# A change to a kernel

A Trainium2 kernel in raw Bass. Each change is traced through the code before it is run; then its result is given, and at the end why.

## The inputs

From the reference program:

~~~python
kernel_name = 'mk_flamingo_gated_d1_seqx_r4_56dd21'
~~~

The reference program's inputs, by name, type and shape:

~~~text
x: float32 [4, 512, 256]
ctx_768: float32 [4, 1601, 192]
g_xattn: float32 [1]
g_ffn: float32 [1]
L0_xattn_Wq: float32 [256, 256]
L0_xattn_bq: float32 [256]
L0_xattn_Wk: float32 [192, 256]
L0_xattn_bk: float32 [256]
L0_xattn_Wv: float32 [192, 256]
L0_xattn_bv: float32 [256]
L0_xattn_W1: float32 [256, 512]
L0_xattn_b1: float32 [512]
L0_xattn_W2: float32 [512, 256]
L0_xattn_b2: float32 [256]
L0_ffn_Wg_s: float32 [512, 256]
L0_ffn_Wu_s: float32 [512, 256]
L0_ffn_Wd_s: float32 [256, 512]
L0_ffn_Wg: float32 [8, 512, 256]
L0_ffn_Wu: float32 [8, 512, 256]
L0_ffn_Wd: float32 [8, 256, 512]
L0_ffn_Wr: float32 [8, 256]
L0_ffn_rb: float32 [8]
~~~

## The kernel

This version passes the check below. Parts that the changes do not touch are left out, as marked.

~~~python
from contextlib import ExitStack
import numpy as np
import concourse.bass as bass
from concourse import mybir
ALU = mybir.AluOpType
ACT = mybir.ActivationFunctionType
AX = mybir.AxisListType
F32 = mybir.dt.float32
F32R = mybir.dt.float32r
I32 = mybir.dt.int32
U32 = mybir.dt.uint32
P = 128
B, N, D = 4, 512, 256
M, C = 1601, 192
H, HD = 16, 16
F1 = 512
E = 8
DMA_RING = 4096
EPS = 1e-5
SCALE = HD ** -0.5
NT = N // P
TT = B * NT
MT = (M + P - 1) // P
MP = 1604
KCUT = (0, 402, 804, 1204, MP)
VJOBS = (MT + 1) // 2
UNITS = B * H // 4
F2 = 512
FK = F2 // P
PARTS = 4 * (N + MP)
# ... lines 31 to 48 stand in the diff
LEAD = 3
NR = 3
NSP = 2
SFULL = 512
STAIL = 68
SJOBS = 26
ROWS = 64
VW = HD + 1
def tile_of(i):
    if i < EARLY:
        return i
    return i - NBLK if i >= EARLY + NBLK else None
# ... lines 61 to 78 left out
def schedule():
    def scores(u):
        begun = [(p, t, 0) for p in range(2) for t in range(NT)] if u == 0 else []
# ... lines 82 to 132 left out
    parts = [k[6:7], k[7:8], q[1:2]] + [[("V", 0, g, i)] for g in range(VJOBS) for i in range(min(2, MT - 2 * g))]
# ... lines 134 to 141 left out
    last = ([("SUM", UNITS - 1), ("OT", b, 0), ("OT", b, 1)] + [("W1", b, f) for f in range(F1 // P)] +
            [("W2", b, 0), ("W2", b, 1)])
    return first, early, [(m // MT, m % MT, chunks[m], others[m]) for m in range(UNITS * MT)], last
def build(nc, I, O):
    with ExitStack() as whole:
        def kept(name, shape):
            return whole.enter_context(nc.sbuf_tensor(name, shape, F32))
        x1 = kept("x1", [P, TT, D])
        stats, mv = kept("stats", [P, TT, 6]), kept("mv", [P, TT, 2])
        veps, power, rstd = kept("veps", [P, TT]), kept("power", [P, TT]), kept("rstd", [P, TT])
        tg = kept("tg", [P, 2])
        ident = kept("ident", [P, P])
        rows_dram = nc.dram_tensor("rows", (B * N, D), F32).ap()
        picked_dram = nc.dram_tensor("picked", (SLOTS + NBLK * P, D), F32).ap()
        with nc.sbuf_tensor("c0_lo", [P, MP], F32R) as c0_lo:
            pass
        cold = kept("cold", [P, 2 * MP])
        wgu_s = cold[:, 0:4 * F2].rearrange("p (k n) -> p k n", k=2)
# ... lines 160 to 162 left out
        with nc.sbuf_tensor("up_hi", [P, E, 2, F2], F32R) as up_hi:
            pass
        with ExitStack() as layer:
            halves = Halves(nc, layer)
        with ExitStack() as layer:
            lists = Lists(nc, layer)
        kept("under", [P, UNDER])
        with nc.sbuf_tensor("front", [P, PARTS - TT * D], F32):
            with nc.sbuf_tensor("gate_hi", [P, E, 2, F2], F32R) as gate_hi:
                pass
        parts = kept("parts", [P, PARTS])
# ... lines 174 to 182 stand in the diff
            return layer.enter_context(nc.sbuf_tensor(name, shape, dt))
        self.wq = sb("wq", [P, 2, D])
        with nc.sbuf_tensor("w_rest", [P, 4 * D], F32R) as rest:
            self.w_rest = rest
        self.w_kv = sb("w_kv", [P, 4 * D])
# ... lines 188 to 190 left out
class Lists:
    def __init__(self, nc, layer):
        def sb(name, shape, dt=F32):
            return layer.enter_context(nc.sbuf_tensor(name, shape, dt))
# ... lines 195 to 209 left out
        self.lane_i, self.lane = sb("lane_i", [P, 2, TT], I32), sb("lane", [P, 2, TT])
        self.first_row = sb("first_row", [P, 2, TT])
        self.col_i, self.col = sb("col_i", [P, P], I32), sb("col", [P, P])
# ... lines 213 to 216 left out
def load_expert(sp, I, e, gu, down, done):
    for k in range(2):
        rows = slice(k * P, (k + 1) * P)
        sp.dma_start(gu[:, k, 0:F2], I["WgT"][e, rows, :]).then_inc(done, 16)
        sp.dma_start(gu[:, k, F2:2 * F2], I["WuT"][e, rows, :]).then_inc(done, 16)
    sp.dma_start(down, I["WdT"][e].rearrange("(k p) n -> p k n", p=P)).then_inc(done, 16)
def rstd_on_pool(nc, pool, tiles, mv, veps, rstd, power, ready, at, done, before):
    n = tiles.stop - tiles.start
    pool.wait_ge(ready, at)
    nc.gpsimd.tensor_scalar(veps[:, tiles], mv[:, tiles, 1], EPS, None, ALU.add).then_inc(done, 1)
# ... lines 227 to 233 stand in the diff
                      if item[0] != "S" and (item[0] != "V" or item[3] == 0)]
    order = before + [job for _, _, _, jobs in steps for job in jobs] + last_jobs
    place = {job: n for n, job in enumerate(order)}
    pairs = [item for item in early if item[0] == "S"] + [pair for _, _, chunk, _ in steps for pair in chunk]
    pair_at = {pair: n for n, pair in enumerate(pairs)}
# ... lines 239 to 245 stand in the diff
        return ring_at[user] % NR
    def bank_owner(user):
        n = ring_at[user]
        return ring[n - NR] if n >= NR else None
    by_act = [job for job in order if job[0] in ("XT", "V", "OT", "W1")]
    by_dve = [job for job in order if job[0] not in ("XT", "V", "OT", "W1")]
    leading = [job for job in order if job[0] in ("Q", "K")]
    freed = {job: n + 1 for jobs in (by_act, by_dve) for n, job in enumerate(jobs)}
    hi_count = {job: n + 1 for n, job in enumerate(leading)}
    def count(job):
        return place[job] + 1
    with ExitStack() as ctx:
        def sb(name, shape, dt=F32):
            return ctx.enter_context(nc.sbuf_tensor(name, shape, dt))
        def sem(name):
            return ctx.enter_context(nc.semaphore(name))
        s_ps = ctx.enter_context(nc.psum_tensor("s_ps", [P, NSP, 2, 512], F32))
        ring_ps = ctx.enter_context(nc.psum_tensor("ring_ps", [P, NR, 512], F32))
        pv_ps = ctx.enter_context(nc.psum_tensor("pv_ps", [P, 512], F32))
        gates = sb("gates", [P, 2])
        wq = halves.wq
        wk0_lo, wv0_lo, wk1_lo, wv1_lo = (halves.w_rest[:, i * D:(i + 1) * D] for i in range(4))
        wk0, wv0, wk1, wv1 = (halves.w_kv[:, i * D:(i + 1) * D] for i in range(4))
        bq, bk, b1 = sb("bq", [P, 2]), sb("bk", [P, 2]), sb("b1", [P, F1 // P])
        b2 = sb("b2", [P, D])
# ... lines 271 to 295 left out
        x_loaded, w_loaded = [sem(f"x_loaded{b}") for b in range(B)], sem("w_loaded")
# ... lines 297 to 308 left out
        s_full, s_free = sem("s_full"), sem("s_free")
        job_full, free_act, free_dve = sem("job_full"), sem("free_act"), sem("free_dve")
# ... lines 311 to 316 left out
        ws_loaded = sem("ws_loaded")
# ... lines 318 to 327 left out
        def _(sp):
            def load_x(b):
                sp.dma_start(x1[:, b * NT:(b + 1) * NT, :],
                             I["x"][b].rearrange("(t p) d -> p t d", p=P)).then_inc(x_loaded[b], 16)
            def load_ctx(b):
                sp.wait_ge(job_full, count(("V", b - 1, VJOBS - 1)))
                for dst, r0, r1 in ((c0, 0, P), (c1[0:C - P], P, C), (c1[C - P:P], P, C)):
                    sp.dma_start(dst[:, 0:M], I["ctxT"][b, r0:r1, :]).then_inc(ctx_loaded, 16)
                    sp.dma_start(dst[:, M:MP], I["ctxT"][b, r0:r1, 2 * M - MP:M]).then_inc(ctx_loaded, 16)
            cut = KCUT[2]
            load_x(0)
            sp.dma_start(c0[:, 0:cut], I["ctxT"][0, 0:P, 0:cut]).then_inc(ctx_begun, 16)
            sp.dma_start(c1[0:C - P, 0:cut], I["ctxT"][0, P:C, 0:cut]).then_inc(ctx_begun, 16)
            for dst, r0, r1 in ((c0, 0, P), (c1, P, C)):
                sp.dma_start(dst[0:r1 - r0, cut:M], I["ctxT"][0, r0:r1, cut:M]).then_inc(ctx_loaded, 16)
                sp.dma_start(dst[0:r1 - r0, M:MP], I["ctxT"][0, r0:r1, 2 * M - MP:M]).then_inc(ctx_loaded, 16)
            def load_first_stacks():
                half = slice(0, KCUT[2])
                rest = slice(KCUT[2], MP)
                sp.wait_ge(free_dve, freed["K", 0, 0, 1])
# ... lines 348 to 350 left out
                sp.wait_ge(free_dve, freed["Q", 0, 0])
# ... lines 352 to 354 left out
                sp.wait_ge(free_dve, freed["K", 0, 0, 3])
# ... lines 356 to 358 left out
            def load_stacks(u):
                b, hg = divmod(u, 4)
                sp.wait_ge(free_dve, max(freed["K", b, hg // 2, 3], freed["Q", b, hg // 2]))
                if u >= NKB:
                    sp.wait_ge(st_full, 4 * MT * (u - NKB + 1))
                rows, dt = slice(64 * (hg % 2), 64 * (hg % 2) + 64), hg // 2
# ... lines 365 to 369 left out
            def load_rows(u):
                sp.wait_ge(free_dve, freed["MX", u])
# ... lines 372 to 393 left out
            for u in range(UNITS):
# ... lines 395 to 399 left out
                else:
                    sp.wait_ge(xn2_ready, NT * (B - 1))
                    sp.dma_start(rows_dram[0:LAST.start * P, :].rearrange("(t p) d -> p t d", p=P),
                                 xn2[:, 0:LAST.start, :]).then_inc(rows_stored, 16)
                if hg == 2 and b + 2 < B:
                    load_ctx(b + 2)
                if u == UNITS - 2:
                    sp.wait_ge(job_full, count(("V", B - 1, VJOBS - 1)))
                    load_expert(sp, I, E, wgu_s, wd_s, ws_loaded)
            sp.wait_ge(rows_stored, 16)
            sp.wait_ge(ws_loaded, 80)
        @block.gpsimd
        def _(pool):
            nc.gpsimd.memset(power[:], -0.5)
            nc.gpsimd.memset(ident[:], 0.0).then_inc(pool_ready, 1)
# ... lines 415 to 423 left out
            def normalise(b):
                pool.wait_ge(rstd_ready, 2 * (b + 1))
                pool.wait_ge(job_full, count(("XT", b - 1, 1)))
                for t in range(NT):
                    i = b * NT + t
                    nc.gpsimd.tensor_scalar(xn[:, t, :], x1[:, i, :], mv[:, i, 0:1], rstd[:, i:i + 1],
                                            ALU.subtract, ALU.mult).then_inc(xn_ready, 1)
            def add_bias(b):
                pool.wait_ge(xn_ready, NT * (b + 1))
                pool.wait_ge(var_ready, first_at[b])
                for i in range(b * NT, (b + 1) * NT):
                    nc.gpsimd.tensor_tensor(x1[:, i, :], x1[:, i, :], gb2[:], ALU.add).then_inc(biased, 1)
            def second_norm(b):
                tiles = range(b * NT, (b + 1) * NT)
# ... lines 438 to 496 left out
        def _(act):
# ... lines 498 to 509 left out
            def take(job):
# ... lines 511 to 520 left out
                elif kind == "K":
                    _, b, dt, q = job
                    act.wait_ge(job_full, count(job))
                    nc.scalar.activation(kc[:, dt, 0, KCUT[q]:KCUT[q + 1]], slot[:, 0:KCUT[q + 1] - KCUT[q]], ACT.Identity,
                                         bias=bk[:, dt:dt + 1]).then_inc(hi_ready, 1)
# ... lines 526 to 558 left out
            def exp(idx):
# ... lines 560 to 564 left out
                nc.scalar.activation(probs[0:w, m % NPB, h, :], ring_ps[0:w, bank(("st", idx)), :], ACT.Exp,
                                     scale=SCALE).then_inc(exp_done, 1)
# ... lines 567 to 582 left out
        def _(pe):
            def free_bank(user):
# ... lines 585 to 588 left out
                elif user in by_act:
                    pe.wait_ge(free_act, freed[user])
                else:
                    pe.wait_ge(free_dve, freed[user])
            def value_tile(slot, b, mt):
                w, i = key_rows(mt), mt % 2
                products = (((c0, wv0), (c1, wv1)) if b == 0 else
# ... lines 596 to 609 left out
            def do(job):
# ... lines 611 to 618 left out
                elif kind == "Q":
# ... lines 620 to 622 left out
                    pe.wait_ge(free_act, freed["XT", b, 1])
# ... lines 624 to 626 left out
                elif kind == "K":
                    _, b, dt, q = job
                    if b == 0:
# ... lines 630 to 632 left out
                        products = ((wk0, c0), (wk1, c1))
                    else:
                        pe.wait_ge(w_lo, 4)
                        pe.wait_ge(ctx_lo, 8 * (b - 1) + 2 * (q + 1))
                        products = ((wk0_hi, c0_hi), (wk0_lo, c0_hi), (wk0_hi, c0_lo),
# ... lines 638 to 653 left out
                elif kind == "OT":
                    _, b, dt = job
                    pe.wait_ge(free_dve, freed["SUM", 4 * b + 3])
# ... lines 657 to 666 left out
                elif kind == "LT":
                    b = job[1]
                    pe.wait_ge(free_dve, freed["XT2", b, 1])
# ... lines 670 to 672 left out
                elif kind == "LG":
                    pe.wait_ge(free_dve, freed["LT", job[1]])
# ... lines 675 to 677 left out
                elif kind == "W1":
                    _, b, f = job
                    pe.wait_ge(free_act, freed["OT", b, 1])
# ... lines 681 to 683 left out
                elif kind == "W2":
                    _, b, half = job
                    pe.wait_ge(free_act, freed["W1", b, F1 // P - 1])
# ... lines 687 to 692 left out
            def score(pair):
# ... lines 694 to 699 left out
                if n >= NSP:
                    pe.wait_ge(s_free, n - NSP + 1)
                for i in range(NT) if t == NT else (t,):
                    for j in range(2):
                        rows = slice(64 * j, 64 * j + ROWS - 1)
# ... lines 705 to 711 left out
            def st(idx):
# ... lines 713 to 718 left out
                rows = slice(64 * (h % 2), 64 * (h % 2) + ROWS)
                nc.tensor.matmul(ring_ps[0:w, bank(("st", idx)), :], kst[u % NKB][rows, h // 2, mt * P:mt * P + w],
                                 qst[u % NKB][rows, h // 2, :], start=True, stop=True).then_inc(st_full, 1)
            def pv(m):
# ... lines 723 to 726 left out
                if mt == 0:
                    pe.wait_ge(free_act, freed["V", b, VJOBS - 1])
# ... lines 729 to 746 left out
            pe.wait_ge(free_dve, freed["MX", 0])
            pe.wait_ge(free_act, freed["V", 0, VJOBS - 1])
            for u, mt, chunk, jobs in steps:
                at = 4 * (MT * u + mt)
                if at > 0:
                    st(at - 1)
                st(at)
# ... lines 754 to 770 stand in the diff
            def own(ins):
                parts[0] += 1
                ins.then_inc(dve_part, 1)
                dve.wait_ge(dve_part, parts[0])
# ... lines 775 to 784 left out
            def statistics(b, mt):
                if 1 <= mt <= NT:
                    dve.wait_ge(x_loaded[b], 16)
                    i = b * NT + mt - 1
                    nc.vector.bn_stats(stats[:, i, :], x1[:, i, :]).then_inc(stats_ready, 1)
# ... lines 790 to 796 left out
            def normalise():
                dve.wait_ge(rstd_ready, 2)
                for t in range(NT):
                    nc.vector.tensor_scalar(xn[:, t, :], x1[:, t, :], mv[:, t, 0:1], rstd[:, t:t + 1],
                                            ALU.subtract, ALU.mult).then_inc(xn_ready, 1)
            def second_statistics(b, mt):
                i = b * NT + mt - 1
                if 1 <= mt <= NT:
                    dve.wait_ge(free_dve, freed["W2", b, 1])
                    nc.vector.bn_stats(stats[:, i, :], x1[:, i, :]).then_inc(stats2_ready, 1)
# ... lines 807 to 811 left out
            def top_of(pair):
# ... lines 813 to 817 left out
                if t < NT:
                    nc.vector.tensor_reduce(mpart[:, :, p, t, q], s_ps[:, n % NSP], AX.X, ALU.max).then_inc(s_free, 1)
                else:
                    nc.vector.tensor_reduce(mpart[:, :, p, :, q], s_ps[:, n % NSP, :, 0:NT * STAIL].rearrange(
                                                "p j (t c) -> p j t c", c=STAIL), AX.X, ALU.max).then_inc(s_free, 1)
                if (p, t) == (1, NT):
                    dve.wait_ge(s_free, n + 1)
                    if u >= 1:
                        dve.wait_ge(job_full, count(("MX", u - 1)))
                    nc.vector.tensor_reduce(mx[:], mpart[:].rearrange("p j i t q -> p (j i) t q"), AX.X, ALU.max).then_inc(mx_ready, 1)
            def do(job):
# ... lines 829 to 833 left out
                if kind == "LT":
                    if job[1] > 0:
                        dve.wait_ge(job_full, count(("LG", job[1] - 1)))
                    nc.vector.tensor_copy(across[:], slot[0:E, :]).then_inc(free_dve, 1)
                elif kind == "LG":
                    at = job[1] * NT
                    nc.vector.tensor_tensor(logit[:, at:at + NT], slot[:, 0:NT * E].rearrange("p (t e) -> p t e", e=E),
                                            rb[:, None, :].to_broadcast([P, NT, E]), ALU.add
                                            ).then_inc(free_dve, 1)
                elif kind == "XT2":
                    _, b, k = job
                    nc.vector.tensor_copy(xn2T[:, b * NT:(b + 1) * NT, k, :], slot.rearrange("p (t n) -> p t n", n=P)
                                          ).then_inc(free_dve, 1)
                elif kind == "Q":
                    _, b, dt = job
                    dve.wait_ge(hi_ready, hi_count[job])
                    nc.vector.scalar_tensor_tensor(out=qc[:, dt, 1, :], in0=slot, scalar=bq[:, dt:dt + 1],
                                                   in1=qc[:, dt, 0, :].bitcast(F32), op0=ALU.add, op1=ALU.subtract
                                                   ).then_inc(free_dve, 1)
                elif kind == "K":
# ... lines 854 to 856 left out
                    nc.vector.scalar_tensor_tensor(out=kc[:, dt, 1, cols], in0=slot[:, 0:KCUT[q + 1] - KCUT[q]],
                                                   scalar=bk[:, dt:dt + 1],
                                                   in1=kc[:, dt, 0, cols].bitcast(F32), op0=ALU.add, op1=ALU.subtract
                                                   ).then_inc(free_dve, 1)
                elif kind == "MX":
# ... lines 862 to 864 left out
                    nc.vector.tensor_scalar(mneg[:], slot[0:16, 0:P], -1.0, None, ALU.mult).then_inc(free_dve, 1)
                elif kind == "SUM":
                    u = job[1]
                    b, hg = divmod(u, 4)
                    if hg == 0 and b > 0:
                        dve.wait_ge(job_full, count(("OT", b - 1, 1)))
                    sums = slot.rearrange("p (t h j) -> p t h j", t=NT, h=4)
                    own(nc.vector.reciprocal(rden[:], sums[:, :, :, HD]))
                    nc.vector.tensor_tensor(onT[:, :, 4 * hg:4 * hg + 4, :], sums[:, :, :, 0:HD],
                                            rden[:, :, :, None].to_broadcast([P, NT, 4, HD]), ALU.mult
                                            ).then_inc(free_dve, 1)
                elif kind == "W2":
# ... lines 877 to 879 left out
                    nc.vector.scalar_tensor_tensor(out=x1[:, at:at + 2, :].rearrange("p t d -> p (t d)"), in0=slot,
                                                   scalar=tg[:, 0:1],
                                                   in1=x1[:, at:at + 2, :].rearrange("p t d -> p (t d)"),
                                                   op0=ALU.mult, op1=ALU.add).then_inc(free_dve, 1)
            normalise()
            for item in first + early:
                if item[0] == "S":
                    top_of(item)
                elif item[0] != "V":
                    do(item)
            for u, mt, chunk, jobs in steps:
                b, hg = divmod(u, 4)
# ... lines 892 to 900 stand in the diff
                    second_statistics(b - 1, mt)
# ... lines 902 to 908 stand in the diff
            return ctx.enter_context(nc.sbuf_tensor(name, shape, dt))
        def sem(name):
            return ctx.enter_context(nc.semaphore(name))
        gu_ps = ctx.enter_context(nc.psum_tensor("gu_ps", [P, 2, 2, 512], F32))
        ht_ps = ctx.enter_context(nc.psum_tensor("ht_ps", [P, 2, 512], F32))
        y_ps = ctx.enter_context(nc.psum_tensor("y_ps", [P, 512], F32))
        t_ps = ctx.enter_context(nc.psum_tensor("t_ps", [P, 512], F32))
        hot_row = sb("hot_row", [P, 2, TT, P], F32R)
        with nc.sbuf_tensor("wgu_lo", [P, E, 2, 2 * F2], F32R) as wgu_lo:
            pass
        wgu = sb("wgu", [P, E, 2, 2 * F2])
        wd = sb("wd", [P, E, FK, D])
        h_sb = sb("h_sb", [P, 2, F2])
        hT = sb("hT", [P, 2, FK, P])
# ... lines 923 to 933 left out
        lane_i, lane, first_row = lists.lane_i, lists.lane, lists.first_row
        col_i, col, id_i, ids = lists.col_i, lists.col, lists.id_i, lists.ids
# ... lines 936 to 941 left out
        sq = sem("sq")
        xn2_ready, turned, xn2T_ready = sem("xn2_ready"), sem("turned"), sem("xn2T_ready")
        logits_full, logits_ready, exp_ready = sem("logits_full"), sem("logits_ready"), sem("exp_ready")
# ... lines 945 to 957 stand in the diff
        y_stored = [sem(f"y_stored{i}") for i in range(NXB)]
# ... lines 959 to 964 stand in the diff
            for e in range(E):
                load_expert(sp, I, e, wgu[:, e], wd[:, e], w_e[e])
            for i in range(NXB):
                sp.wait_ge(y_stored[i], 16 * ((NBLK - 1 - i) // NXB + 1))
            for b in range(B):
# ... lines 970 to 973 left out
            for t, last, count in ends():
                sp.wait_ge(y_out if last == "y_out" else combined, count)
                sp.dma_start(O["out"][t // NT, (t % NT) * P:(t % NT + 1) * P, :], x1[:, t, :]).then_inc(out_done, 16)
            sp.wait_ge(out_done, 16 * TT)
        @block.gpsimd
        def _(pool):
# ... lines 980 to 986 left out
            nc.gpsimd.iota(id_i[:], pattern=[[B * N, 2], [P, TT]], base=1, channel_multiplier=1).then_inc(consts, 1)
            nc.gpsimd.iota(trash_i[:], pattern=[[P, NBLK]], base=SLOTS + 1, channel_multiplier=1).then_inc(consts, 1)
# ... lines 989 to 1000 left out
            for r in range(NBLK):
                if r + AHEAD < NBLK:
                    gather(r + AHEAD)
                pool.wait_ge(y_out, EARLY + r + 1)
# ... lines 1005 to 1007 left out
        def _(act):
            def silu(i):
                act.wait_ge(gu_full, i + 1)
                if i >= 2:
                    act.wait_ge(ht_full, i - 1)
                nc.scalar.activation(h_sb[:, i % 2, :], gu_ps[:, i % 2, 0, :], ACT.Silu).then_inc(silu_done, 1)
            def high_block(r):
                act.wait_ge(t_full, r + 1)
                if r >= 2:
# ... lines 1017 to 1022 stand in the diff
                    act.wait_ge(turned, 1)
                    act.wait_ge(rows_stored, 16)
                if e == 4:
                    act.wait_ge(held_full, 1)
                nc.scalar.activation(gate_hi[:, e], wgu[:, e, :, 0:F2], ACT.Copy).then_inc(gate_hi_ready, 1)
# ... lines 1028 to 1034 stand in the diff
                act.wait_ge(ht_full, i + 1)
                if i >= 2:
                    act.wait_ge(y_full, i - 1)
                nc.scalar.activation(hT[:, i % 2].rearrange("p k n -> p (k n)"), ht_ps[:, i % 2, :],
                                     ACT.Copy).then_inc(ht_copied, 1)
# ... lines 1040 to 1048 stand in the diff
                if i >= 1:
                    take_ht(i - 1)
# ... lines 1051 to 1056 stand in the diff
                    high_up(e)
        @block.tensor
        def _(pe):
# ... lines 1060 to 1066 stand in the diff
                last.then_inc(turned, 1)
            def logits():
                pe.wait_ge(xn2T_ready, 2)
                for t in range(LAST.start, LAST.stop):
                    for k in range(2):
                        last = nc.tensor.matmul(t_ps[:, t * E:(t + 1) * E], xn2T[:, t, k, :],
                                                wr[:, k, :], start=(k == 0), stop=(k == 1))
                last.then_inc(logits_full, 1)
            def ranks():
# ... lines 1076 to 1079 left out
                nc.tensor.matmul(t_ps[:, at:at + n], lower[:], flat, start=True, stop=True)
                nc.tensor.matmul(t_ps[:, at + n:at + 2 * n], ones[:], flat, start=True, stop=True
                                 ).then_inc(rank_full, 1)
            def inverse():
                at = 3 * TT * E
                for n in range(2 * TT):
# ... lines 1086 to 1091 stand in the diff
            def turn_block(r):
                pe.wait_ge(xb_loaded[r % NXB], 16 * (r // NXB + 1))
                if r >= 1:
                    pe.wait_ge(xt_ready, r)
                for k in range(2):
                    last = nc.tensor.transpose(t_ps[:, k * P:(k + 1) * P], xb[:, r % NXB, k * P:(k + 1) * P], ident[:])
                last.then_inc(t_full, 1)
            def gate_up(i):
                if i >= 2:
                    pe.wait_ge(h_ready, i - 1)
                r = i - EARLY
# ... lines 1103 to 1127 stand in the diff
                pe.wait_ge(h_ready, i + 1)
                if i >= 2:
                    pe.wait_ge(ht_copied, i - 1)
                for k in range(FK):
                    last = nc.tensor.transpose(ht_ps[:, i % 2, k * P:(k + 1) * P], h_sb[:, i % 2, k * P:(k + 1) * P],
                                               ident[:])
# ... lines 1134 to 1163 stand in the diff
            def own(ins):
# ... lines 1165 to 1170 stand in the diff
            own(last)
# ... lines 1172 to 1177 stand in the diff
                                        ALU.subtract, ALU.mult).then_inc(xn2_ready, 1)
            dve.wait_ge(consts, 7)
            nc.vector.tensor_copy(col[:], col_i[:])
            nc.vector.tensor_copy(ids[:], id_i[:])
            nc.vector.tensor_copy(trash[:], trash_i[:])
            own(nc.vector.tensor_copy(count_f[:], count_i[:]))
            nc.vector.tensor_scalar(rows_f[:], count_f[:], float(P), None, ALU.mult)
            nc.vector.tensor_scalar(thr[:], count_f[:, 0:TT], float(P), None, ALU.mult)
# ... lines 1186 to 1194 stand in the diff
                                            "p (t e) -> p t e", e=E), rb[:, None, :].to_broadcast([P, NT, E]),
                                        ALU.add).then_inc(logits_ready, 1)
                dve.wait_ge(exp_ready, 1)
                own(nc.vector.tensor_scalar(logit[:], prob[:], 1.0, None, ALU.add))
# ... lines 1199 to 1211 left out
            def make_slots():
# ... lines 1213 to 1228 left out
                own(nc.vector.tensor_tensor(pos[:], t_ps[:, TT * E:2 * TT * E].rearrange("p (t e) -> p t e", e=E),
                                            base[:, None, :].to_broadcast([P, TT, E]), ALU.add))
                own(nc.vector.tensor_tensor(pos[:, 1:TT], pos[:, 1:TT], upto[:, src, 0:TT - 1], ALU.add))
                for c in range(2):
                    own(nc.vector.tensor_tensor(pick[:], hot[:, c], pos[:], ALU.mult))
                    own(nc.vector.tensor_reduce(slot_f[:, c], pick[:], AX.X, ALU.add))
                own(nc.vector.tensor_copy(slot_i[:], slot_f[:]))
# ... lines 1236 to 1248 stand in the diff
                                        ids[:, c, tiles, None].to_broadcast([P, HOT, NCOL]), ALU.mult
                                        ).then_inc(hot_ready, 1)
            def make_lists():
                dve.wait_ge(held_full, 1)
                own(nc.vector.tensor_copy(held[:], t_ps[:, 3 * TT * E:3 * TT * E + NBLK]))
                own(nc.vector.tensor_scalar(second[:], held[:], float(B * N), float(-B * N), ALU.is_gt, ALU.mult))
                own(nc.vector.tensor_scalar(token_f[:], held[:], -1.0, 0.0, ALU.add, ALU.max))
                own(nc.vector.tensor_tensor(token_f[:], token_f[:], second[:], ALU.add))
                nc.vector.tensor_copy(token[:], token_f[:]).then_inc(token_ready, 1)
                own(nc.vector.tensor_tensor(past[:, :, 0:E - 1], rows_f[:, 0:NBLK, None].to_broadcast([P, NBLK, E - 1]),
                                            base[:, None, 1:E].to_broadcast([P, NBLK, E - 1]), ALU.is_ge))
                own(nc.vector.tensor_reduce(owner_f[:], past[:, :, 0:E - 1], AX.X, ALU.add))
                nc.vector.tensor_copy(owner[:], owner_f[:]).then_inc(owner_ready, 1)
                own(nc.vector.scalar_tensor_tensor(out=pad[:], in0=held[:], scalar=0.0, in1=trash[:],
                                                   op0=ALU.is_equal, op1=ALU.mult))
                own(nc.vector.scalar_tensor_tensor(out=target_f[:], in0=held[:], scalar=-1.0, in1=pad[:],
                                                   op0=ALU.add, op1=ALU.add))
# ... lines 1266 to 1277 stand in the diff
                    dve.wait_ge(gu_full, EARLY + r - 1)
                nc.vector.tensor_tensor(xb_lo[:, r % 2].rearrange("p k n -> p (k n)"), t_ps[:, 0:2 * P],
                                        xb_hi[:, r % 2].rearrange("p k n -> p (k n)").bitcast(F32), ALU.subtract
                                        ).then_inc(xt_ready, 1)
            def rest_gate(e):
                dve.wait_ge(gate_hi_ready, e + 1)
                nc.vector.tensor_tensor(wgu_lo[:, e, :, 0:F2], wgu[:, e, :, 0:F2], gate_hi[:, e].bitcast(F32),
                                        ALU.subtract).then_inc(lo_ready, 1)
            def rest_up(e):
                dve.wait_ge(up_hi_ready, e + 1)
                nc.vector.tensor_tensor(wgu_lo[:, e, :, F2:2 * F2], wgu[:, e, :, F2:2 * F2], up_hi[:, e].bitcast(F32),
                                        ALU.subtract).then_inc(lo_ready, 1)
            def take_y(i):
                dve.wait_ge(y_full, i + 1)
                r, t = i - EARLY, tile_of(i)
# ... lines 1293 to 1299 stand in the diff
                    dve.wait_ge(y_stored[r % NXB], 16 * (r // NXB))
                nc.vector.tensor_copy(ysb[:, r % NXB, :], y_ps[:, 0:D]).then_inc(y_out, 1)
            def combine(i):
                for c in range(2):
                    for t in combines(i):
                        if c == 0:
                            dve.wait_ge(picked_loaded[t // NT], 32)
                            dve.wait_ge(y_out, min(t if t < EARLY else t + NBLK, i - 2) + 1)
                        else:
                            dve.wait_ge(halved, t + 1)
                        nc.vector.scalar_tensor_tensor(out=x1[:, t, :], in0=picked[:, t // NT, c, t % NT, :],
# ... lines 1311 to 1332 stand in the diff
                if i in AT_HOT:
                    for g in AT_HOT[i]:
                        make_hot(g)
# ... lines 1336 to 1362 left out
    for name, (source, turned) in _INS.items():
# ... lines 1364 to 1375 left out
~~~

## The check

Each version is built for the chip and then run in the instruction-level simulator with its race detector on. The run must end, and the outputs must be finite and agree with the reference within bounds. A version can fail by a data race, a semaphore race, a deadlock, NaN or inf, wrong values, a read of memory that it has not written, or a refusal by the build. The simulator fills memory that was never written with NaN and refuses most reads of bytes that still belong to an earlier tile. The race detector takes semaphore waits and drains, with what follows from them, as order. Queue order serves between TensorE's matmuls and transposes, except in the row-tile case below; on another engine it does not order a compute instruction's write after an earlier compute instruction's read, whatever the distance. It also counts as data races, when nothing orders them, two engines on one PSUM bank and 32-partition quadrant, reads included; two matmuls from different row tiles of one tiling mode into one bank and quadrant; and two Pool instructions in which different Q7 cores both read or both write the same 16 partitions, the cores being counted from each operand's start partition. A wait on an engine's compute instruction covers its earlier compute instructions. Most reads of SBUF or PSUM bytes last written under another tensor's name are refused, padding included.

## Change 1, to the kernel above

~~~diff
--- before.py
+++ after.py
@@ -31,18 +31,20 @@
 TOP = 2
 NBLK = (TOP * B * N - E) // P + E
 NXB = 4
-EARLY = 11
+EARLY = 10
 FRONT = 9
 SLOTS = TOP * B * N
-COMBINED = (2, 4, 4, 3, 3)
+COMBINED = (4, 4, 5, 3)
 NCOL = NBLK + NBLK % 2
 HOT = 8
 AHEAD = 5
 LAST = slice(TT - NT, TT)
 UNDER = E * 2 * F2 - FRONT * D
-AT_LOGITS, AT_RANKS, AT_INVERSE = 1, 3, 7
-AT_GATE, AT_UP = {2: range(0, 3), 5: range(3, 4), 7: range(4, 8)}, {8: range(0, 4), 9: range(4, 8)}
-AT_REST = {2: range(0, 3), 6: range(3, 4), 7: range(4, 8)}
+AT_LOGITS, AT_RANKS, AT_INVERSE = 2, 3, 6
+AT_GATE = {3: range(0, 3), 5: range(3, 4), 6: range(4, 8)}
+AT_UP = {7: range(0, 5), 8: range(5, 7)}
+AT_REST = {5: range(0, 3), 6: range(3, 8)}
+AT_REST_UP = {7: range(0, 5)}
 AT_HOT = {4: (0, 1), 5: (2, 3)}
 NKB = 3
 NPB = 2
@@ -174,9 +176,11 @@
         xn2T = parts[:, 0:TT * D].rearrange("p (t k n) -> p t k n", k=2, n=P)
         xn2 = parts[:, PARTS - TT * D:PARTS].rearrange("p (t d) -> p t d", d=D)
         shared = (xn2, xn2T, wgu_s, wd_s, wr, rb, logit)
-        attention(nc, I, x1, stats, mv, veps, power, rstd, tg, ident, rows_dram, parts, cold, c0_lo, shared, halves)
+        gu_full = whole.enter_context(nc.semaphore("gu_full"))
+        attention(nc, I, x1, stats, mv, veps, power, rstd, tg, ident, rows_dram, parts, cold, c0_lo, shared, halves,
+                  gu_full)
         experts(nc, I, O, x1, stats, mv, veps, power, rstd, tg, ident, rows_dram, picked_dram, shared, lists,
-                gate_hi, up_hi)
+                gate_hi, up_hi, gu_full)
 class Halves:
     def __init__(self, nc, layer):
         def sb(name, shape, dt=F32):
@@ -227,7 +231,7 @@
     pool.wait_ge(done, before + 1)
     nc.gpsimd.tensor_tensor(rstd[:, tiles], veps[:, tiles], power[:, 0:n], ALU.pow).then_inc(done, 1)
 def attention(nc, I, x1, stats, mv, veps, power, rstd, tg, ident, rows_dram,
-              parts, cold, c0_lo, shared, halves):
+              parts, cold, c0_lo, shared, halves, gu_full):
     xn2, xn2T, wgu_s, wd_s, wr, rb, logit = shared
     first, early, steps, last_jobs = schedule()
     before = first + [item[0:3] if item[0] == "V" else item for item in early
@@ -239,7 +243,9 @@
     ring = list(before)
     for u, mt, _, jobs in steps:
         m = MT * u + mt
-        ring += [("st", idx) for idx in (4 * m - 1, 4 * m) if idx >= 0] + jobs + [("st", 4 * m + 1), ("st", 4 * m + 2)]
+        mids, tops = [job for job in jobs if job[0] != "MX"], [job for job in jobs if job[0] == "MX"]
+        ring += [("st", idx) for idx in (4 * m - 1, 4 * m) if idx >= 0] + mids
+        ring += [("st", 4 * m + 1), ("st", 4 * m + 2)] + tops
     ring += [("st", 4 * MT * UNITS - 1)] + last_jobs
     ring_at = {user: n for n, user in enumerate(ring)}
     def bank(user):
@@ -754,17 +760,34 @@
                 for pair in chunk[0:1]:
                     score(pair)
                 for job in jobs:
-                    do(job)
+                    if job[0] != "MX":
+                        do(job)
                 for pair in chunk[1:2]:
                     score(pair)
                 st(at + 1)
                 st(at + 2)
+                for job in jobs:
+                    if job[0] == "MX":
+                        do(job)
                 if at > 0:
                     pv(MT * u + mt - 1)
             st(4 * MT * UNITS - 1)
             pv(MT * UNITS - 1)
+            def begin_shared(t, f, k):
+                last = nc.tensor.matmul(s_ps[:, t, f, :], xn2T[:, t, k, :], wgu_s[:, k, f * F2:(f + 1) * F2],
+                                        start=(k == 0), stop=(k == 1))
+                if (f, k) == (1, 1):
+                    last.then_inc(gu_full, 1)
+            pe.wait_ge(s_free, len(pairs))
+            pe.wait_ge(ws_loaded, 80)
+            pe.wait_ge(free_dve, freed["XT2", 0, 1])
+            waits = [("SUM", UNITS - 1), ("OT", B - 1, 0), ("W1", B - 1, 0), ("W2", B - 1, 0)]
             for job in last_jobs:
+                if job in waits:
+                    n = waits.index(job)
+                    begin_shared(0, n // 2, n % 2)
                 do(job)
+            begin_shared(1, 0, 0)
         @block.vector
         def _(dve):
             parts = [0]
@@ -892,9 +915,13 @@
                 for pair in chunk[0:1]:
                     top_of(pair)
                 for job in jobs:
-                    do(job)
+                    if job[0] != "MX":
+                        do(job)
                 for pair in chunk[1:2]:
                     top_of(pair)
+                for job in jobs:
+                    if job[0] == "MX":
+                        do(job)
                 if hg == 0 and b + 1 < B:
                     statistics(b + 1, mt)
                 if hg == 3 and b > 0:
@@ -902,7 +929,7 @@
             for job in last_jobs:
                 do(job)
 def experts(nc, I, O, x1, stats, mv, veps, power, rstd, tg, ident, rows_dram, picked_dram, shared, lists,
-            gate_hi, up_hi):
+            gate_hi, up_hi, gu_full):
     xn2, xn2T, wgu_s, wd_s, wr, rb, logit = shared
     with ExitStack() as ctx:
         def sb(name, shape, dt=F32):
@@ -945,13 +972,14 @@
         owner_ready = sem("owner_ready")
         cnt_ready, rank_full = sem("cnt_ready"), sem("rank_full")
         hot_ready, held_full = sem("hot_ready"), sem("held_full")
+        slots_done, squared, row_ready = sem("slots_done"), sem("squared"), sem("row_ready")
         token_ready, target_ready = sem("token_ready"), sem("target_ready")
         lists_done = sem("lists_done")
         gate_hi_ready, up_hi_ready, lo_ready = sem("gate_hi_ready"), sem("up_hi_ready"), sem("lo_ready")
         xb_hi_ready = sem("xb_hi_ready")
         rows_stored = sem("last_rows_stored")
         step = sem("step")
-        gu_full, silu_done, h_ready = sem("gu_full"), sem("silu_done"), sem("h_ready")
+        silu_done, h_ready = sem("silu_done"), sem("h_ready")
         ht_full, ht_copied, y_full, y_out = sem("ht_full"), sem("ht_copied"), sem("y_full"), sem("y_out")
         t_full, xt_ready = sem("t_full"), sem("xt_ready")
         xb_loaded = [sem(f"xb_loaded{i}") for i in range(NXB)]
@@ -959,6 +987,8 @@
         picked_loaded = [sem(f"picked_loaded{b}") for b in range(B)]
         halved, combined, out_done = sem("halved"), sem("combined"), sem("out_stored")
         JOBS = TT + NBLK
+        def y_of(i):
+            return (t_ps if i == JOBS - 1 else y_ps)[:, 0:D]
         block = ctx.enter_context(nc.Block())
         @block.sync
         def _(sp):
@@ -1017,6 +1047,16 @@
                     act.wait_ge(gu_full, EARLY + r - 1)
                 nc.scalar.activation(xb_hi[:, r % 2].rearrange("p k n -> p (k n)"), t_ps[:, 0:2 * P], ACT.Copy
                                      ).then_inc(xb_hi_ready, 1)
+            def make_rows(g):
+                act.wait_ge(slots_done, 1)
+                c, t = divmod(HOT * g, TT)
+                for i in range(t, t + HOT):
+                    last = nc.scalar.activation(hot_row[:, c, i, :], col[:], ACT.Square, scale=-1.0,
+                                                bias=lane[:, c, i:i + 1])
+                last.then_inc(squared, 1)
+                act.wait_ge(squared, g // 2 + 1)
+                rows = hot_row[:, c, t:t + HOT].rearrange("p t n -> p (t n)")
+                nc.scalar.activation(rows, rows.bitcast(F32), ACT.Relu, scale=-1.0, bias=1.0).then_inc(row_ready, 1)
             def high_gate(e):
                 act.wait_ge(w_e[e], 80)
                 if e == 0:
@@ -1028,7 +1068,7 @@
             def high_up(e):
                 if e == 0:
                     act.wait_ge(lists_done, 1)
-                if e == 4:
+                if e == UNDER // (2 * F2):
                     act.wait_ge(gu_full, FRONT)
                 nc.scalar.activation(up_hi[:, e], wgu[:, e, :, F2:2 * F2], ACT.Copy).then_inc(up_hi_ready, 1)
             def take_ht(i):
@@ -1040,9 +1080,15 @@
             for i in range(JOBS + 1):
                 if 0 <= i + 1 - EARLY < NBLK:
                     high_block(i + 1 - EARLY)
+                if i == EARLY - 1:
+                    high_up(7)
+                if i == AT_LOGITS:
+                    act.wait_ge(turned, 1)
+                    nc.scalar.activation(xn2T[:, LAST, 1, :], ht_ps[:, 0].rearrange("p (t n) -> p t n", n=P), ACT.Copy
+                                         ).then_inc(xn2T_ready, 1)
                 if i < JOBS:
                     silu(i)
-                if i == 0:
+                if i == 1:
                     act.wait_ge(xn2_ready, NT)
                     act.dma_start(rows_dram[LAST.start * P:LAST.stop * P, :].rearrange("(t p) d -> p t d", p=P),
                                   xn2[:, LAST, :]).then_inc(rows_stored, 16)
@@ -1051,6 +1097,8 @@
                 if i == AT_LOGITS:
                     act.wait_ge(logits_ready, 1)
                     nc.scalar.activation(prob[:], logit[:], ACT.Exp, scale=-1.0).then_inc(exp_ready, 1)
+                if i in AT_HOT:
+                    make_rows(AT_HOT[i][1])
                 for e in AT_GATE.get(i, ()):
                     high_gate(e)
                 for e in AT_UP.get(i, ()):
@@ -1060,7 +1108,8 @@
             owners = {}
             def turn_last():
                 pe.wait_ge(xn2_ready, NT)
-                for k, bank in enumerate((t_ps, y_ps)):
+                pe.wait_ge(ht_copied, 1)
+                for k, bank in enumerate((t_ps, ht_ps[:, 0])):
                     for t in range(NT):
                         last = nc.tensor.transpose(bank[:, t * P:(t + 1) * P],
                                                    xn2[:, LAST.start + t, k * P:(k + 1) * P], ident[:])
@@ -1086,6 +1135,8 @@
                     c, t = divmod(n, TT)
                     if n % HOT == 0:
                         pe.wait_ge(hot_ready, n // HOT + 1)
+                        if n // HOT % 2 == 1:
+                            pe.wait_ge(row_ready, n // HOT // 2 + 1)
                     last = nc.tensor.matmul(t_ps[:, at:at + NCOL], hot_row[:, c, t, :], hot_blk[:, c, t, :],
                                             start=(n == 0), stop=(n == 2 * TT - 1))
                 last.then_inc(held_full, 1)
@@ -1103,25 +1154,31 @@
                 if r == 0:
                     for e in range(E):
                         pe.wait_ge(w_e[e], 80)
-                    pe.wait_ge(lo_ready, 2 * E)
+                    pe.wait_ge(lo_ready, E)
                 if tile_of(i) is None:
                     pe.wait_ge(xt_ready, r + 1)
                 for f in range(2):
+                    if f == 1 and r == 0:
+                        pe.wait_ge(lo_ready, 2 * E)
+                    if f == 1 and i == AT_LOGITS:
+                        turn_last()
                     if f == 1 and 0 <= r + 1 < NBLK:
                         if r + 1 == 0:
                             pe.wait_ge(owner_ready, 1)
                         owners[r + 1] = pe.value_load(owner[0:1, r + 1:r + 2], min_val=0, max_val=E - 1)
                     if tile_of(i) is not None:
-                        products = [(xn2T[:, tile_of(i), k, :], wgu_s[:, k, f * F2:(f + 1) * F2]) for k in range(2)]
+                        begun = i == 1 and f == 0
+                        products = [(xn2T[:, tile_of(i), k, :], wgu_s[:, k, f * F2:(f + 1) * F2])
+                                    for k in range(begun, 2)]
                     else:
-                        e = bass.ds(owners[r], 1)
+                        e, begun = bass.ds(owners[r], 1), False
                         products = []
                         for k in range(2):
                             hi, lo = (up_hi if f else gate_hi)[:, e, k, :], wgu_lo[:, e, k, f * F2:(f + 1) * F2]
                             x_hi, x_lo = xb_hi[:, r % 2, k, :], xb_lo[:, r % 2, k, :]
                             products += [(x_hi, hi), (x_hi, lo), (x_lo, hi)]
                     for n, (x, w) in enumerate(products):
-                        last = nc.tensor.matmul(gu_ps[:, i % 2, f, :], x, w, start=(n == 0),
+                        last = nc.tensor.matmul(gu_ps[:, i % 2, f, :], x, w, start=(n == 0 and not begun),
                                                 stop=(n == len(products) - 1))
                 last.then_inc(gu_full, 1)
             def turn_hidden(i):
@@ -1134,30 +1191,28 @@
                 last.then_inc(ht_full, 1)
             def down(i):
                 pe.wait_ge(ht_copied, i + 1)
-                if i >= 1:
+                if 1 <= i < JOBS - 1:
                     pe.wait_ge(y_out, i)
                 r = i - EARLY
                 for k in range(FK):
                     w = wd_s[:, k, :] if tile_of(i) is not None else wd[:, bass.ds(owners[r], 1), k, :]
-                    last = nc.tensor.matmul(y_ps[:, 0:D], hT[:, i % 2, k, :], w, start=(k == 0), stop=(k == FK - 1))
+                    last = nc.tensor.matmul(y_of(i), hT[:, i % 2, k, :], w, start=(k == 0), stop=(k == FK - 1))
                 last.then_inc(y_full, 1)
             for i in range(JOBS + 2):
+                if 0 <= i + 1 - EARLY < NBLK:
+                    turn_block(i + 1 - EARLY)
+                if 1 <= i < JOBS:
+                    gate_up(i)
+                if i == AT_LOGITS:
+                    logits()
+                if 1 <= i <= JOBS:
+                    turn_hidden(i - 1)
                 if i == AT_INVERSE:
                     inverse()
-                if 0 <= i + 1 - EARLY < NBLK:
-                    turn_block(i + 1 - EARLY)
-                if i < JOBS:
-                    gate_up(i)
-                if i == 1:
-                    turn_last()
-                if 1 <= i <= JOBS:
-                    turn_hidden(i - 1)
-                if i == AT_LOGITS:
-                    logits()
+                if i >= 2:
+                    down(i - 2)
                 if i == AT_RANKS:
                     ranks()
-                if i >= 2:
-                    down(i - 2)
         @block.vector
         def _(dve):
             own_steps = [0]
@@ -1165,6 +1220,12 @@
                 own_steps[0] += 1
                 ins.then_inc(step, 1)
                 dve.wait_ge(step, own_steps[0])
+            def hidden(i):
+                dve.wait_ge(silu_done, i + 1)
+                if i >= 2:
+                    dve.wait_ge(ht_full, i - 1)
+                nc.vector.tensor_tensor(h_sb[:, i % 2, :], h_sb[:, i % 2, :], gu_ps[:, i % 2, 1, :],
+                                        ALU.mult).then_inc(h_ready, 1)
             last_tiles = range(LAST.start, LAST.stop)
             for t in last_tiles:
                 last = nc.vector.bn_stats(stats[:, t, :], x1[:, t, :])
@@ -1172,6 +1233,7 @@
             for t in last_tiles:
                 last = nc.vector.bn_aggr(mv[:, t, :], stats[:, t, :])
             last.then_inc(ln, 1)
+            hidden(0)
             dve.wait_ge(sq, 2)
             for t in last_tiles:
                 nc.vector.tensor_scalar(xn2[:, t, :], x1[:, t, :], mv[:, t, 0:1], rstd[:, t:t + 1],
@@ -1186,9 +1248,8 @@
             nc.vector.tensor_scalar(tri[:], tri_i[:], 0.0, None, ALU.is_gt)
             def take_last():
                 dve.wait_ge(turned, 1)
-                for k, bank in enumerate((t_ps, y_ps)):
-                    nc.vector.tensor_copy(xn2T[:, LAST, k, :], bank[:].rearrange("p (t n) -> p t n", n=P)
-                                          ).then_inc(xn2T_ready, 1)
+                nc.vector.tensor_copy(xn2T[:, LAST, 0, :], t_ps[:].rearrange("p (t n) -> p t n", n=P)
+                                      ).then_inc(xn2T_ready, 1)
             def route():
                 dve.wait_ge(logits_full, 1)
                 nc.vector.tensor_tensor(logit[:, LAST], t_ps[:, LAST.start * E:LAST.stop * E].rearrange(
@@ -1236,13 +1297,15 @@
                 own(nc.vector.tensor_scalar(lane_i[:], slot_i[:], P - 1, None, ALU.bitwise_and))
                 own(nc.vector.tensor_copy(lane[:], lane_i[:]))
                 own(nc.vector.tensor_tensor(first_row[:], slot_f[:], lane[:], ALU.subtract))
+                nc.vector.sem_inc(slots_done, 1)
             def make_hot(g):
                 if g > 0:
                     dve.wait_ge(hot_ready, g)
                 c, t = divmod(HOT * g, TT)
                 tiles = slice(t, t + HOT)
-                nc.vector.tensor_tensor(hot_row[:, c, tiles], col[:, None, :].to_broadcast([P, HOT, P]),
-                                        lane[:, c, tiles, None].to_broadcast([P, HOT, P]), ALU.is_equal)
+                if g % 2 == 0:
+                    nc.vector.tensor_tensor(hot_row[:, c, tiles], col[:, None, :].to_broadcast([P, HOT, P]),
+                                            lane[:, c, tiles, None].to_broadcast([P, HOT, P]), ALU.is_equal)
                 own(nc.vector.tensor_tensor(in_blk[:], rows_f[:, None, :].to_broadcast([P, HOT, NCOL]),
                                             first_row[:, c, tiles, None].to_broadcast([P, HOT, NCOL]), ALU.is_equal))
                 nc.vector.tensor_tensor(hot_blk[:, c, tiles], in_blk[:],
@@ -1266,12 +1329,6 @@
                 nc.vector.tensor_copy(target[:], target_f[:]).then_inc(target_ready, 1)
                 own(nc.vector.tensor_scalar(gated[:], top[:, :, 0:2], tg[:, 1:2], None, ALU.mult))
                 nc.vector.sem_inc(lists_done, 1)
-            def hidden(i):
-                dve.wait_ge(silu_done, i + 1)
-                if i >= 2:
-                    dve.wait_ge(ht_full, i - 1)
-                nc.vector.tensor_tensor(h_sb[:, i % 2, :], h_sb[:, i % 2, :], gu_ps[:, i % 2, 1, :],
-                                        ALU.mult).then_inc(h_ready, 1)
             def take_block(r):
                 dve.wait_ge(xb_hi_ready, r + 1)
                 if r >= 2:
@@ -1293,7 +1350,7 @@
                 if t is not None:
                     if t >= EARLY and i + 2 > combined_at(t):
                         dve.wait_ge(combined, t + 1)
-                    nc.vector.scalar_tensor_tensor(out=x1[:, t, :], in0=y_ps[:, 0:D], scalar=tg[:, 1:2],
+                    nc.vector.scalar_tensor_tensor(out=x1[:, t, :], in0=y_of(i), scalar=tg[:, 1:2],
                                                    in1=x1[:, t, :], op0=ALU.mult, op1=ALU.add).then_inc(y_out, 1)
                     return
                 if r >= NXB:
@@ -1311,22 +1368,27 @@
                                                        scalar=gated[:, t, c:c + 1], in1=x1[:, t, :], op0=ALU.mult,
                                                        op1=ALU.add).then_inc(combined if c else halved, 1)
             for i in range(JOBS + 2):
-                if i == 1:
+                if i == AT_LOGITS:
                     take_last()
+                if i == AT_INVERSE:
+                    make_lists()
+                if i == EARLY - 1:
+                    rest_up(5)
                 if 0 <= i + 1 - EARLY < NBLK:
                     take_block(i + 1 - EARLY)
-                if i < JOBS:
+                if i == EARLY - 1:
+                    rest_up(6)
+                    rest_up(7)
+                if 1 <= i < JOBS:
                     hidden(i)
                 if i == AT_LOGITS:
                     route()
-                if i == AT_INVERSE:
-                    make_lists()
                 if i >= 2:
                     take_y(i - 2)
                 combine(i)
                 for e in AT_REST.get(i, ()):
                     rest_gate(e)
-                for e in AT_UP.get(i, ()):
+                for e in AT_REST_UP.get(i, ()):
                     rest_up(e)
                 if i == AT_RANKS:
                     make_slots()
~~~

### Trace

1. Hunks in order.
- Constants: EARLY becomes 10, COMBINED changes, AT_* tables move, AT_REST_UP is new.
- `gu_full` is allocated in `whole` and passed to both phases.
- The ring order puts "MX" after `st(4m+2)`; PE and DVE loops follow.
- `begin_shared` adds PE matmuls into `s_ps`.
- New semaphores `slots_done`, `squared`, `row_ready`. `y_of` sends the last job to `t_ps`.
- ACT gains `make_rows`, an early `high_up(7)`, and a copy of `ht_ps[:, 0]`; the `high_up` guard is now `UNDER // (2 * F2)`.
- PE: `turn_last` moves into `gate_up(AT_LOGITS)`, `gate_up(0)` is dropped, and `begun` appears for job 1.
- DVE: `hidden(0)` is hoisted, `take_last` is halved, `rest_up` is rescheduled.

2. Constants. COMBINED sums to 4+4+5+3 = 16 = TT. The code of `combines` is left out. AT_GATE covers 0..7. AT_UP covers 0..6 and `high_up(7)` adds the last. AT_REST covers 0..7. AT_REST_UP covers 0..4, with 5, 6, 7 called at i = 9. Each expert is split once per half, so `lo_ready` reaches 16.

3. Does the MX move break bank ownership? The ring list is `mids`, then two `st`, then `tops`. PE runs non-MX jobs, `st(at+1)`, `st(at+2)`, then MX, which agrees with the ring. DVE frees by `freed`, taken from `order`, which still lists `jobs` as scheduled. That agrees only if MX is last among the DVE jobs of its step; `others` is built in left-out lines, so this stays open and is not counted. The MX read on DVE now follows `top_of` of `chunk[1:2]`, which waits only for a score PE issues before MX. No cycle is visible.

4. `begin_shared`. The guards are `pe.wait_ge(s_free, len(pairs))`, so every DVE read of `s_ps` is done; `ws_loaded, 80`, five DMAs of 16 from `load_expert`; and `freed["XT2", 0, 1]`, which covers tiles 0..3 of `xn2T`. The `ws_loaded` load is issued in unit UNITS-2 after the last V, with no need of the last jobs, so no deadlock. The four calls before SUM, OT0, W1-0 and W2-0 give (f,k) = (0,0), (0,1), (1,0), (1,1) on `s_ps[:, 0, f]`, and the last raises `gu_full` to 1. `begin_shared(1, 0, 0)` starts `s_ps[:, 1, 0]` and leaves it open. Every bank holds one group, so the zero region that the Trainium skill's PSUM page describes, one bank by the quadrants written, clears no other group.

5. Who reads these results, and under which name? `s_ps` is a `psum_tensor("s_ps", [P, NSP, 2, 512])` in the stack of `attention`. In `experts`, unchanged: `gu_ps = ctx.enter_context(nc.psum_tensor("gu_ps", [P, 2, 2, 512], F32))`. Both are the first PSUM allocation shown in their functions, four banks each, so the intended addresses coincide. Only `gu_full` was added to the parameters; the handle `s_ps` is not passed.

6. Is `gu_ps[:, 0]` ever written as `gu_ps` before job 0 reads it? PE now runs `if 1 <= i < JOBS: gate_up(i)`, so job 0 has no `gate_up`. The next writer of `gu_ps[:, 0]` is `gate_up(2)`, which waits `h_ready >= 1`, meaning after `hidden(0)`. The ACT reader: `silu(0)` waits `gu_full >= 1`, already met, and runs `nc.scalar.activation(h_sb[:, 0, :], gu_ps[:, 0, 0, :], ACT.Silu)`. Those 2 KiB per partition were last written under "s_ps". The check refuses most reads of bytes last written under another tensor's name. `hidden(0)` does the same with `gu_ps[:, 0, 1, :]`. Nothing printed rebinds the name, so the refusal follows.

7. Job 1 meets the same boundary. With `begun` true, the product list is k = 1 only and `start=(n == 0 and not begun)` is False, so the matmul adds onto the partial sum of `s_ps[:, 1, 0]`. By value this would be right, since the quadrants' bits in that bank were set by `start=True`. By name it adds to bytes of another tensor. It comes after `silu(0)` or beside it.

8. `turn_last` in `gate_up(2)` at f = 1. It waits `ht_copied >= 1`, from `take_ht(0)` at ACT i = 1, ahead of the ACT wait on `turned` at i = 2. It writes `t_ps` and `ht_ps[:, 0]`. ACT and DVE each read one bank and raise `xn2T_ready` by 1; `logits` waits 2 before writing `t_ps`. The next writer of `ht_ps[:, 0]` is `turn_hidden(2)`, after `logits` on PE. Ordered.

9. `make_rows`. `slots_done` is raised on DVE at the end of `make_slots` (i = 3), after `own` waits; ACT waits it at i = 4. For g = 1 the slice is c = 0, tiles 8..15; for g = 3, c = 1, tiles 8..15. `Square(lane - col)` then `Relu(1 - sq)` gives 1 on equality and 0 elsewhere. `squared` is awaited at 1 and 2, which covers the eight earlier writes. DVE writes `hot_row` only for even g. `inverse` waits `row_ready` 1 and 2 at n = 8 and 24. `bias=1.0` is an immediate, which the ScalarE page allows.

10. Order at i = 6 and i = 9. PE runs `turn_hidden(5)` before `inverse`; `make_lists` opens DVE trip 6 and waits `held_full`, which needs only hidden 5 and the hot rows of trip 5. ACT's `high_gate(4)` waits the same count. At i = 9 PE's `turn_block(0)` feeds `high_block(0)`, then `high_up(7)`; DVE ends `rest_up(7)` before `hidden(9)`. `gate_up(10)` waits `lo_ready` 8, all gates because `rest_up` begins at i = 7, then 16. No cycle.

11. `up_hi` guard. UNDER = 8192 - 2304 = 5888, and 5888 // 1024 = 5. Block 5 covers 5120..6143 and is the first to enter `parts`. The 2304 floats beyond are nine tiles, and `gu_full >= 9` covers jobs 0..8. Closed by that wait.

12. The last job writes `t_ps[:, 0:D]`. The last block's readers of `t_ps` are covered by `xt_ready`, awaited in `gate_up`; `take_y` reads `y_of(i)` after `y_full`. Skipping `y_out` is sound because the banks differ.

13. Weighing. Ordering and arithmetic close in the printed lines, apart from the hidden job order of step 3 and the new combine schedule, whose code is left out. The certain fault is the handover across names: `silu(0)` reads `gu_ps` where only `s_ps` was written. It occurs on every schedule, as the first read of the expert phase's `gu_ps`. The forecast is a refused read of another tensor's bytes; the remaining doubt is whether that refusal reaches PSUM handed over at the same address.

Verdict before the run: it reads memory that it has not written, or goes out of bounds (chance of passing: 29 in 100).

### Result

The version read memory that it had not written, or went out of bounds.

~~~text
RuntimeError: Attempt to read data for psum tensor gu_ps (id: 4) accessed memory that's potentially conflicting with
  - s_ps (line 268, 
~~~

## Trying a fix

Step 6 found this fault: the refused psum tensor is `gu_ps`, its conflicting writer is `s_ps`, and the message is cut after line 268. Steps 5 and 7 hold too. Jobs 0 and 1 both need one named allocation spanning both functions.

~~~diff
--- before.py
+++ after.py
@@ -178,8 +178,9 @@
         shared = (xn2, xn2T, wgu_s, wd_s, wr, rb, logit)
         gu_full = whole.enter_context(nc.semaphore("gu_full"))
+        gu_ps = whole.enter_context(nc.psum_tensor("gu_ps", [P, NSP, 2, 512], F32))
         attention(nc, I, x1, stats, mv, veps, power, rstd, tg, ident, rows_dram, parts, cold, c0_lo, shared, halves,
-                  gu_full)
+                  gu_full, gu_ps)
         experts(nc, I, O, x1, stats, mv, veps, power, rstd, tg, ident, rows_dram, picked_dram, shared, lists,
-                gate_hi, up_hi, gu_full)
+                gate_hi, up_hi, gu_full, gu_ps)
 class Halves:
     def __init__(self, nc, layer):
@@ -232,5 +233,5 @@
     nc.gpsimd.tensor_tensor(rstd[:, tiles], veps[:, tiles], power[:, 0:n], ALU.pow).then_inc(done, 1)
 def attention(nc, I, x1, stats, mv, veps, power, rstd, tg, ident, rows_dram,
-              parts, cold, c0_lo, shared, halves, gu_full):
+              parts, cold, c0_lo, shared, halves, gu_full, s_ps):
     xn2, xn2T, wgu_s, wd_s, wr, rb, logit = shared
     first, early, steps, last_jobs = schedule()
@@ -266,5 +267,4 @@
         def sem(name):
             return ctx.enter_context(nc.semaphore(name))
-        s_ps = ctx.enter_context(nc.psum_tensor("s_ps", [P, NSP, 2, 512], F32))
         ring_ps = ctx.enter_context(nc.psum_tensor("ring_ps", [P, NR, 512], F32))
         pv_ps = ctx.enter_context(nc.psum_tensor("pv_ps", [P, 512], F32))
@@ -930,5 +930,5 @@
                 do(job)
 def experts(nc, I, O, x1, stats, mv, veps, power, rstd, tg, ident, rows_dram, picked_dram, shared, lists,
-            gate_hi, up_hi, gu_full):
+            gate_hi, up_hi, gu_full, gu_ps):
     xn2, xn2T, wgu_s, wd_s, wr, rb, logit = shared
     with ExitStack() as ctx:
@@ -937,5 +937,4 @@
         def sem(name):
             return ctx.enter_context(nc.semaphore(name))
-        gu_ps = ctx.enter_context(nc.psum_tensor("gu_ps", [P, 2, 2, 512], F32))
         ht_ps = ctx.enter_context(nc.psum_tensor("ht_ps", [P, 2, 512], F32))
         y_ps = ctx.enter_context(nc.psum_tensor("y_ps", [P, 512], F32))
~~~

One handle now carries the writes of `begin_shared` and the reads of `silu(0)` and `hidden(0)`, and job 1 adds to its own tensor. Four banks stay allocated throughout; attention adds 3 + 1 and experts 2 + 1 + 1, so each totals eight. The waits are unchanged. The remaining risk is a fault that the early stop hid: the moved "MX" job, the split hot rows, or the new combine schedule, whose code is left out. That risk looks moderate to small. Chance of passing: 85 in 100.

The patched version passed the check.

The run confirms that one allocation, created in `whole` and passed to both functions, removes the refused read; no other fault showed in the simulator, and the patched version was not run on a chip. The address of the handover no longer depends on two allocations coinciding. Where they already coincided, which the conflict in the message suggests, the program does the same as before and the patch only quiets the check. The try's "Steps 5 and 7 hold too" is too broad for step 7, whose order of job 1 against `silu(0)` is not fixed. No wait is added, and the early products, the moved "MX" job and the split hot rows all stay. No hunk was tested alone, so none is proven on its own.

## Why change 1 failed

The rule is the check's: most reads of bytes last written under another tensor's name are refused. The kernel before the change also allocated `gu_ps` in `experts`, but `gate_up(0)` filled its first half there before `silu(0)` and `hidden(0)` read it.

Both allocations had four banks and were the first PSUM allocation shown in their functions. If their addresses agree, a chip would find the right sums, since the Trainium skill's PSUM page ties the `has_written` bits to physical PSUM. The objection is then the checker's alone (not run).

The trace in hindsight. The forecast was right. Steps 5 and 6 decided it. Four steps (3, 7, 10 and 13) are false or too strong, all harmless. Step 10 says `held_full` "needs only hidden 5 and the hot rows of trip 5". `inverse` also waits `hot_ready` 4, which includes groups 0 and 1 of trip 4, and `row_ready` 2 from ACT's trips 4 and 5, and `turn_hidden(5)` ahead of it waits `ht_copied` 4. All come from earlier trips, so no cycle arises. Step 7 places job 1's matmul "after `silu(0)` or beside it", and step 13 calls `silu(0)` the first read; `gate_up(1)` has no wait on `silu(0)`, so nothing orders the two and the matmul may come first. Step 3 says `top_of` "waits only for a score"; for the pair `(1, NT)` it also waits `s_free` and, from unit 1 on, `job_full` for the MX of the unit before, and the patched version keeps those waits. Its condition is also too weak: `count(job)` numbers all jobs of a step in `order`, while PE now does MX after the others, so MX must be last among all jobs of its step, not only among the DVE jobs. Step 3 left the MX order open on left-out lines; the patched version keeps that code and passes, which settles it for the simulator. The doubt in step 13, whether the refusal reaches PSUM, is settled by the message.

To carry over. When a change starts a result in one phase and reads it in the next, check that both phases use the same tensor handle; a shared semaphore orders the read but does not make the checker accept bytes written under another name.
